# A change to a kernel

A Trainium2 kernel in raw Bass. Each change is traced through the code before it is run; then its result is given, and at the end why.

## The inputs

The reference program's inputs, by name, type and shape:

~~~text
x: float32 [4, 128, 512]
ctx_512: float32 [4, 2048, 256]
L0_xattn_Wq: float32 [512, 512]
L0_xattn_bq: float32 [512]
L0_xattn_Wk: float32 [256, 512]
L0_xattn_bk: float32 [512]
L0_xattn_Wv: float32 [256, 512]
L0_xattn_bv: float32 [512]
L0_attn_D: float32 [512]
L0_attn_Lambda_re: float32 [64]
L0_attn_Lambda_im: float32 [64]
L0_attn_log_dt: float32 [512]
L0_attn_W_re: float32 [512, 64]
L0_attn_W_im: float32 [512, 64]
L0_ffn_w_gate: float32 [512, 8]
L0_ffn_b_gate: float32 [8]
L0_ffn_W1: float32 [8, 512, 2048]
L0_ffn_b1: float32 [8, 2048]
L0_ffn_W2: float32 [8, 2048, 512]
L0_ffn_b2: float32 [8, 512]
~~~

## The kernel

This version passes the check below. Parts that the changes do not touch are left out, as marked.

~~~python
from contextlib import ExitStack
import concourse.bass as bass
from concourse import mybir
F32 = mybir.dt.float32
F32R = mybir.dt.float32r
I32 = mybir.dt.int32
U32 = mybir.dt.uint32
ALU = mybir.AluOpType
ACT = mybir.ActivationFunctionType
AX = mybir.AxisListType.X
P = 128
NB, LQ, D = 4, 128, 512
LK, DC = 2048, 256
NS = 64
NE, DM = 8, 2048
DCH, CCH, MCH = D // P, DC // P, DM // P
KCH = LK // P
NQ = 4
# ... lines 19 to 34 stand in the diff
TABLES = {}
_at = 0
for _name, _n in (("ident", P), ("ones", P), ("cos_f", P), ("sin_f", P), ("cos_t", P), ("sin_t", P),
                  ("pick", P + BL - 1), ("own", HG), ("token", NB), ("earlier", P), ("iota", P), ("blocks", NB), ("rank_e", NE),
                  ("before_e", (NE + 1) * NE)):
# ... lines 40 to 46 stand in the diff
T0, T1, T2, O_BANK = 4, 5, 6, 7
H_BANK, T_BANK, Y_BANK = (4, 5), (6, 7), 0
FILLS = [(S_BANK[d], ("wqk", d)) for d in range(DCH)]
FILLS += [((T0, T1, T2, O_BANK)[b], ("xnT", b)) for b in range(NB)] + [(S_BANK[3], ("bias",))]
# ... lines 51 to 72 left out
def perceiver_layer(nc, x, ctx, ctx_turned, wq_t, wkb_t, bkq, wv, bv, log_dt, w_ri, lam, d_skip,
                    w_gate, b_gate, w1, b1, w2, b2, times, tables, out):
    sorted_rows = nc.dram_tensor("sorted_rows", ((NB + 1) * P, D + 2), F32, kind="Internal").ap()
    with ExitStack() as stack:
        def sb(name, shape, dt=F32):
            return stack.enter_context(nc.sbuf_tensor(name, shape, dt))
        def sem(name):
            return stack.enter_context(nc.semaphore(name))
        bank = stack.enter_context(nc.psum_tensor("bank", [P, 8, 512], F32))
# ... lines 82 to 91 stand in the diff
        hbuf = sb("hbuf", [P, 1024])
        late = sb("late", [P, 5 * D])
        kfreq = late[:, 0:2 * D].rearrange("p (k h) -> p k h", k=2)
        wri = late[:, 2 * D:4 * D].rearrange("p (k h) -> p k h", k=2)
        dt_sb = late[:, 4 * D:5 * D]
        xs_t = late[:].rearrange("p (c n) -> p c n", c=DCH)
        small_at = next_at()
        small = sb("small", [P, 1024])
        tab = sb("tab", [P, TABLE_COLS])
        cols = sb("cols", [P, COLS])
# ... lines 102 to 105 left out
        ident, ones = table("ident"), table("ones")
# ... lines 107 to 131 left out
        def steps_of(first, last):
            return slice(HG * first, HG * last)
        wk_at = 4 * D - DCH * WK
        wk_sb = late[:, wk_at:4 * D].rearrange("p (e c) -> p e c", e=DCH)
        spectra = [[half[:, i * D:(i + 1) * D] for i in range(4)] for half in (work[:, 2048:4096], probs)]
        xn2_t = wri[:, 1, :].rearrange("p (c n) -> p c n", c=DCH)
        wv_sb = hbuf[:].rearrange("p (c n) -> p c n", c=CCH)
        round_v = small[:].rearrange("p (a h) -> p a h", h=D)
        by_group = small[:].rearrange("p (g n) -> p g n", n=2 * HG)
# ... lines 141 to 158 stand in the diff
        _next = [0]
        def col(n):
            _next[0] += n
            assert _next[0] <= COLS
            return cols[:, _next[0] - n:_next[0]]
        lam_c, decay, times_c = col(2), col(1), col(AH + BL + 3)
        step_l, phase_c = times_c[:, 0:AH + BL], times_c[:, AH + BL:]
        step_mag, step_ph = col(AH + BL), step_l
        bn6, mv = col(6), col(2 * NB)
        rstd, var_eps, m_half = col(NB), col(NB), col(NB)
        bkq_sb = col(2 * DCH).rearrange("p (e k) -> p e k", k=2)
        bkq_prod, bkq_sum = col(DCH), col(1)
        qbias, wqb, q_bk = col(3), col(DCH), col(NB)
        row_stats, nbias = col(2 * NB * NQ), col(NB)
        qmax, rsum = row_stats[:, 0:NB * NQ], row_stats[:, NB * NQ:]
# ... lines 174 to 179 stand in the diff
            return tab[:, rt0 + i:rt0 + i + n]
        lmax = route(0, 4)
        lsub = route(4, 32).rearrange("p (b e) -> p b e", e=NE)
# ... lines 183 to 187 left out
        prob = x_ext[:, :, D:D + 1].rearrange("p b o -> p (b o)")
# ... lines 189 to 191 left out
        nwin = tab[:, rt1 + 32:rt1 + 40]
# ... lines 193 to 201 left out
        win_i = icols[:, 0:NE + 1]
        off_i = icols[:, 9:17]
# ... lines 204 to 207 left out
        filled = [sem(f"bank{k}_filled") for k in range(8)]
        drained = [sem(f"bank{k}_drained") for k in range(8)]
        place_loaded = [sem(f"place{k}_loaded") for k in range(NSLOT)]
# ... lines 211 to 218 left out
        b2_loaded = [sem(f"b2_{i}_loaded") for i in range(NB2)]
# ... lines 220 to 232 left out
        xn1_ready, bkq_ready, rmax_ready = sem("xn1_ready"), sem("bkq_ready"), sem("rmax_ready")
        u_ready, xn2_ready = sem("u_ready"), sem("xn2_ready")
        xn2_hi_ready, xn2_lo_ready = sem("xn2_hi_ready"), sem("xn2_lo_ready")
# ... lines 236 to 254 stand in the diff
            b, n = FILL_NO[what]
            eng.wait_ge(filled[b], n)
        def after_read(eng, what):
            b, n = FILL_NO[what]
            eng.wait_ge(drained[b], n)
        def may_fill(eng, what):
            b, n = FILL_NO[what]
            if n > 1:
                eng.wait_ge(drained[b], n - 1)
            return bank[:, b, :]
        def did_fill(ins, what):
            ins.then_inc(filled[FILL_NO[what][0]], 1)
        def may_read(eng, what):
            after_fill(eng, what)
            return bank[:, FILL_NO[what][0], :]
        def did_read(ins, what):
            ins.then_inc(drained[FILL_NO[what][0]], 1)
        def sorted_tokens(eng, c, copy):
# ... lines 273 to 307 stand in the diff
            sp.dma_start(dt_sb, log_dt.partition_broadcast(P)).then_inc(params_loaded, 16)
            sp.dma_start(wk_sb, wkb_t.rearrange("(e p) c -> p e c", p=P)).then_inc(qk_loaded, 16)
            def load_wq(d):
                sp.dma_start(wq_sb[:, :, d * P:(d + 1) * P],
                             wq_t[:, d * P:(d + 1) * P].rearrange("(e p) c -> p e c", p=P)).then_inc(wq_loaded[d], 16)
            def load_x(b):
                sp.dma_start(x_sb[:, b, :], x[b * P:(b + 1) * P, :]).then_inc(x_loaded[b], 16)
# ... lines 315 to 322 left out
            sp.dma_start(tab[:], tables).then_inc(tab_loaded, 16)
            def load_turned(b):
                sp.dma_start(ctx_t[b], ctx_turned[b].rearrange("(c p) n -> p c n", p=P)) \
                    .then_inc(place_loaded[2 * (b % 2)], 16)
            def load_context(b):
                sp.dma_start(ring[:, 2 * (b % 2) + 1, :], ctx[b].rearrange("(p k) c -> p (k c)", p=P)) \
                    .then_inc(place_loaded[2 * (b % 2) + 1], 16)
            load_turned(0)
            load_context(0)
            sp.dma_start(wv_sb, wv.rearrange("(c p) n -> p c n", p=P)).then_inc(wv_loaded, 16)
# ... lines 333 to 335 left out
            sp.dma_start(wri, w_ri.rearrange("k n h -> n k h")).then_inc(wri_loaded, 16)
            sp.dma_start(d_sb, d_skip).then_inc(d_loaded, 16)
            after_fill(sp, ("s", 0, NQ - 1))
            load_turned(2)
            after_fill(sp, ("s", 1, NQ - 1))
            load_turned(3)
            after_fill(sp, ("pv", 0))
            load_context(2)
            after_fill(sp, ("pv", 1))
# ... lines 345 to 351 stand in the diff
                else:
                    src = w2[e].rearrange("(m p) n -> p m n", p=P)[:, (u - 2) * 8:(u - 1) * 8, :]
                    dst = place.rearrange("p (m n) -> p m n", m=8)
# ... lines 355 to 382 stand in the diff
            act.dma_start(lam_c, lam).then_inc(params_loaded, 16)
            act.dma_start(times_c, times).then_inc(params_loaded, 16)
            act.dma_start(bkq_sb, bkq.rearrange("(e p) k -> p e k", p=P)).then_inc(bkq_loaded, 16)
            act.dma_start(wg_sb[:], w_gate.rearrange("(c p) e -> p c e", p=P)).then_inc(gate_loaded, 16)
            act.dma_start(bg_sb[:], b_gate.partition_broadcast(P)).then_inc(gate_loaded, 16)
# ... lines 388 to 401 left out
            def a_sines(i):
                act.wait_ge(a_phase_ready, 2 * i + 2)
                sines = a_tab[:, :, steps_of(max(4 * i, 1), 4 * i + 4)]
                act.activation(sines, sines, ACT.Sin, scale=-TWO_PI).then_inc(a_sin_ready, 1)
            def b_sines(i):
                act.wait_ge(b_turned_ready, 2 * i + 2)
                sines = b_sin1[:, max(4 * i, 1):4 * i + 4, :]
                act.activation(sines, sines, ACT.Sin, scale=-TWO_PI).then_inc(b_sin_ready, 1)
                act.wait_ge(half_ready, 2)
                sines = b_sin2[:, max(4 * i, 1):4 * i + 4, :]
                act.activation(sines, sines, ACT.Sin, scale=-TWO_PI, bias=quarter).then_inc(b_sin_ready, 1)
# ... lines 413 to 436 left out
            def softmax_exp(b, j):
# ... lines 438 to 442 left out
                did_read(act.activation(probs[:, j * 512:(j + 1) * 512], src, ACT.Exp,
                                        bias=nbias[:, b:b + 1], accum_out=rsum[:, NQ * b + j:NQ * b + j + 1]),
# ... lines 445 to 450 left out
            def a_magnitudes(first, last):
                act.wait_ge(step_mag_ready, 1)
                for step in range(first, last):
# ... lines 454 to 457 left out
                    ins = act.activation(a_mags[i][:, :, steps_of(k, k + 1)], heads(dt_sb), ACT.Exp,
                                         scale=step_mag[:, step:step + 1])
# ... lines 460 to 524 left out
            act.activation(pick_r[:], table("pick"), ACT.Identity).then_inc(pick_ready, 1)
# ... lines 526 to 534 left out
            def rows_high(b):
                act.wait_ge(xn2_ready, b + 1)
                act.activation(xn2_hi[b], xn2[:, b, :], ACT.Identity).then_inc(xn2_hi_ready, 1)
# ... lines 538 to 540 left out
            after_fill(act, ("k3", 1))
            act.dma_start(b1_sb, b1).then_inc(bias_loaded, 16)
            act.wait_ge(lsub_ready, 1)
            act.activation(lexp, lsub, ACT.Exp).then_inc(lexp_ready, 1)
            act.wait_ge(windows_ready, 2)
            bounds = [act.value_load(win_i[0:1, e:e + 1], min_val=0, max_val=MAXW) for e in range(2)]
# ... lines 547 to 616 stand in the diff
            def link(ins):
                steps[0] += 1
                ins.then_inc(dve_step, 1)
                dve.wait_ge(dve_step, steps[0])
            dve.memset(m_half, -0.5).then_inc(half_ready, 1)
            dve.memset(quarter, TWO_PI / 4).then_inc(half_ready, 1)
            dve.wait_ge(dt_ready, 2)
            dve.tensor_scalar(step_mag, step_l, decay, -1.0, ALU.mult, ALU.mult).then_inc(step_mag_ready, 1)
            dve.tensor_scalar(step_ph, step_l, lam_c[:, 1:2], 1.0 / TWO_PI, ALU.mult, ALU.mult) \
                .then_inc(step_ph_ready, 1)
            def phases(turns, whole, n, ready):
# ... lines 628 to 631 left out
                dve.tensor_tensor(turns, whole, turns, ALU.subtract).then_inc(ready, 1)
            def a_phases(i):
                first, last = max(2 * i, 1), 2 * i + 2
                phases(a_tab[:, :, steps_of(first, last)], by_group[:, :, steps_of(0, last - first)], i + 1, a_phase_ready)
            def b_phases(i):
                first, last = max(2 * i, 1), 2 * i + 2
                phases(b_sin1[:, first:last, :], round_v[:, 0:last - first, :], AH // 2 + i + 1, b_phase_ready)
            def b_turned(i):
                dve.wait_ge(b_phase_ready, i + 1)
                dve.wait_ge(rows_sent, 32)
                here = b_sin1[:, max(2 * i, 1):2 * i + 2, :]
                dve.scalar_tensor_tensor(out=b_sin2[:, max(2 * i, 1):2 * i + 2, :], in0=here, scalar=-0.25, in1=here,
                                         op0=ALU.is_lt, op1=ALU.add).then_inc(b_turned_ready, 1)
# ... lines 645 to 669 left out
            dve.tensor_reduce(bkq_sum, bkq_prod, AX, ALU.add).then_inc(bkq_ready, 1)
# ... lines 671 to 691 left out
            def row_bias(b):
                link(dve.tensor_reduce(rmax, qmax[:, NQ * b:NQ * b + NQ], AX, ALU.max))
                link(dve.tensor_tensor(rmax_q, rmax, q_bk[:, b:b + 1], ALU.add))
                dve.tensor_tensor(nbias[:, b:b + 1], q_bk[:, b:b + 1], rmax_q, ALU.subtract).then_inc(rmax_ready, 1)
            def a_table(i):
# ... lines 697 to 699 left out
                rows = a_tab[:, :, steps_of(4 * i + first, 4 * i + 4)]
                dve.tensor_tensor(rows, rows, a_mags[i][:, :, steps_of(first, 4)], ALU.mult).then_inc(a_mags_used, 1)
# ... lines 702 to 709 left out
            def b_sum(i):
                rows = fine(i)
                return dve.tensor_tensor(b_sin1[:, rows, :], b_sin1[:, rows, :], b_sin2[:, rows, :], ALU.add)
            def b_table(i):
                rows = fine(i)
# ... lines 715 to 724 left out
                did_read(dve.tensor_tensor(dst, src[:, :, :, two, :], own, ALU.mult), ("k1", f))
# ... lines 726 to 735 left out
                did_read(dve.tensor_copy(k_time, src), ("k2",))
# ... lines 737 to 871 left out
            def rows_low(b):
                dve.wait_ge(xn2_hi_ready, b + 1)
                dve.wait_ge(xn2_ready, b + 1)
                dve.tensor_tensor(xn2_lo[b], xn2[:, b, :], xn2_hi[b], ALU.subtract).then_inc(xn2_lo_ready, 1)
# ... lines 876 to 893 left out
            dve.tensor_tensor(lsub, logits, per_e(lmax), ALU.subtract).then_inc(lsub_ready, 1)
# ... lines 895 to 898 left out
            for b in range(NB):
                link(dve.tensor_tensor(seq_before[:, b + 1, :], seq_before[:, b, :], seq_counts[:, b, :], ALU.add))
            counts = seq_before[:, NB, :]
            did_read(dve.tensor_tensor(slot_e, seq_before[:, 0:NB, :], ranks, ALU.add), ("route",))
# ... lines 903 to 909 stand in the diff
            link(dve.tensor_reduce(slot, slot_e, AX, ALU.add))
            link(dve.tensor_tensor(slot_k, slot.unsqueeze(2).to_broadcast([P, NB, NB]),
                                   table("blocks").unsqueeze(1).to_broadcast([P, NB, NB]), ALU.subtract))
            for b in range(NB):
                dve.tensor_tensor(onehot[:, b, :].rearrange("p (k s) -> p k s", k=NB),
                                  table("iota").unsqueeze(1).to_broadcast([P, NB, P]),
                                  slot_k[:, b, :].unsqueeze(2).to_broadcast([P, NB, P]), ALU.is_equal) \
                    .then_inc(onehot_ready, 1)
            link(dve.tensor_scalar(nwin, nwin, ROUND, None, ALU.add))
            link(dve.tensor_scalar(nwin, nwin, ROUND, None, ALU.subtract))
            link(dve.tensor_tensor(cum_prod, before, nwin.unsqueeze(1).to_broadcast([P, NE + 1, NE]), ALU.mult))
            link(dve.tensor_reduce(cum9, cum_prod, AX, ALU.add))
            dve.tensor_copy(win_i, cum9).then_inc(windows_ready, 1)
# ... lines 923 to 992 stand in the diff
                tiles = slice(0, NB) if k == 1 else slice((k - 2) % NB, (k - 2) % NB + 1)
                pool.wait_ge(var_ready, k)
                pool.tensor_tensor(rstd[:, tiles], var_eps[:, tiles], m_half[:, tiles], ALU.pow) \
# ... lines 996 to 999 left out
            for i in range(2):
                rows = slice(i * P // 2, (i + 1) * P // 2)
                pool.dma_start(sorted_rows[NB * P:, :][rows], pad_rows[rows]).then_inc(rows_sent, 16)
# ... lines 1003 to 1007 left out
            for b in range(NB):
                pool.wait_ge(xn1_ready, b + 1)
                pool.dma_start(x_sb[:, b, :], bv.partition_broadcast(P), accum_op=ALU.add).then_inc(bias_added_to[b], 16)
            for k in range(1, 2 * NB + 1):
                inverse_root(k + 1)
            pool.wait_ge(rows_ready, 2)
            pool.wait_ge(prob_ready, 1)
            for b in range(NB):
                pool.indirect_dma_start(sorted_rows, bass.IndirectOffsetOnAxis(ap=row_i[:, b:b + 1], axis=0),
# ... lines 1017 to 1041 stand in the diff
                return slice(c * P, (c + 1) * P)
            def keep_warm(n, row):
                for _ in range(n):
                    pe.matmul(bank[:, O_BANK, 0:row.shape[1]], row[:, 0:P], row, start=True, stop=True)
# ... lines 1046 to 1085 left out
            def scores(b, j):
                dst = may_fill(pe, ("s", b, j))
                if j == 0:
                    pe.wait_ge(place_loaded[2 * (b % 2)], 16 * (b // 2 + 1))
# ... lines 1090 to 1101 left out
            def probs_context(b, quarters=range(NQ)):
                for j in quarters:
                    if j == 0:
                        may_fill(pe, ("pv", b))
                        pe.wait_ge(place_loaded[2 * (b % 2) + 1], 16 * (b // 2 + 1))
# ... lines 1107 to 1119 left out
            def kernel_in_time():
# ... lines 1121 to 1124 left out
                pe.wait_ge(k_hi_ready, K1 // 2)
                for half in (k_hi, k_lo):
                    if half is k_lo:
                        pe.wait_ge(k_lo_ready, K1 // 2)
# ... lines 1129 to 1234 left out
            def sorting(c, batches):
                for b in batches:
                    dst = may_fill(pe, ("xs", c)) if b == 0 else bank[:, S_BANK[c], :]
                    pe.wait_ge(onehot_ready, b + 1)
                    pe.wait_ge(xn2_lo_ready, b + 1)
                    pe.matmul(dst, xn2_hi[b][:, col_slice(c)], onehot[:, b, :], start=b == 0, stop=False)
                    ins = pe.matmul(dst, xn2_lo[b][:, col_slice(c)], onehot[:, b, :], start=False, stop=b == NB - 1)
                if b == NB - 1:
                    did_fill(ins, ("xs", c))
# ... lines 1244 to 1287 stand in the diff
                pe.wait_ge(drained[b], FILL_COUNT[b])
# ... lines 1289 to 1307 stand in the diff
    def put(name, value):
        lo, hi = TABLES[name]
# ... lines 1310 to 1312 left out
    put("ident", np.eye(P))
# ... lines 1314 to 1370 left out
~~~

## The check

Each version is built for the chip and then run in the instruction-level simulator with its race detector on. The run must end, and the outputs must be finite and agree with the reference within bounds. A version can fail by a data race, a semaphore race, a deadlock, NaN or inf, wrong values, a read of memory that it has not written, or a refusal by the build. The simulator fills memory that was never written with NaN and refuses most reads of bytes that still belong to an earlier tile.

## Change 1, to the kernel above

~~~diff
--- before.py
+++ after.py
@@ -19,16 +19,15 @@
 KPQ = KCH // NQ
 AH, BL = 16, 8
 HG = P // AH
-MAXW = NE + (NB * LQ - NE) // P
-HB_CH = 4
+CT = 4
+TW = P // CT
+MAXW = NE + (NB * LQ - NE) // TW
 NB2 = 2
-NSLOT = 8
-NSPLIT = 4
-BLOCKS = (("h", 0), ("h", 1), ("h", 2), ("o", 0), ("h", 3), ("o", 1), ("o", 2), ("o", 3))
-PARTS = 2 * len(BLOCKS)
-WHOLE = (6, 14, 15)
-HALVED = PARTS - len(WHOLE)
+RING = 10
+NSLOT = RING + 1
 UNITS = 4
+HN = 1024 // CT
+HC = HN // P
 EPS = 1e-5
 ROUND = 1.5 * 2.0 ** 23
 TWO_PI = 6.283185307179586
@@ -40,7 +39,7 @@
     TABLES[_name] = (_at, _at + _n)
     _at += _n
 TABLE_COLS = _at
-COLS = 148
+COLS = 152
 K1 = 16
 WK = DC + 4
 S_BANK = [0, 1, 2, 3]
@@ -82,10 +81,12 @@
         def next_at():
             return -(-nc.sbuf_base // 32) * 32
         ring_at = next_at()
-        ring = sb("ring", [P, NSLOT + 2, 4096])
+        ring = sb("ring", [P, RING, 4096])
         x_ext = sb("x_ext", [P, NB, D + 2])
         x_sb = x_ext[:, :, 0:D]
-        x_rows_w = x_ext[:, 0, :]
+        x_rows_w = x_ext[0:TW, 0, :]
+        y_part = [x_ext[0:TW, k, 0:D] for k in (1, 2)]
+        y_sum = x_ext[0:TW, 3, 0:D]
         work_at = next_at()
         work = sb("work", [P, 4096])
         hbuf_at = next_at()
@@ -141,18 +142,16 @@
         pad_rows = work[:, 0:D + 2]
         k_time = small[:, 0:D]
         b1_sb = small[:, 0:NE * MCH].rearrange("p (e c) -> p e c", e=NE)
-        y_out = small[:, 512:1024]
-        b2_sb = [work[:, i * D:(i + 1) * D] for i in range(NB2)]
-        hid = [work[:, 2048 + i * D:2560 + i * D] for i in range(2)]
-        w_hi = nc.alloc_sbuf_tensor_at("w_hi", [P, NSPLIT, 2, 512], F32R, offset=ring_at + NSLOT * 16384)
-        w_lo = nc.alloc_sbuf_tensor_at("w_lo", [P, NSPLIT, 2, 512], F32R, offset=ring_at + (NSLOT + 1) * 16384)
-        x_hi = nc.alloc_sbuf_tensor_at("x_hi", [P, DCH, P], F32R, offset=work_at + 3072 * 4)
-        x_lo = nc.alloc_sbuf_tensor_at("x_lo", [P, DCH, P], F32R, offset=work_at + 3584 * 4)
+        xw = small[:, NE * MCH:NE * MCH + DCH * TW].rearrange("p (c n) -> p c n", c=DCH)
+        y_out = small[0:TW, 512:1024]
+        b2_sb = [tab[0:TW, P + i * D:P + (i + 1) * D] for i in range(NB2)]
+        hid = [hbuf[:, i * HN:(i + 1) * HN] for i in range(2)]
+        h_t = [hbuf[:, (2 + i) * HN:(3 + i) * HN].rearrange("p (c j n) -> p c j n", c=HC, j=CT) for i in range(2)]
+        w_hi = nc.alloc_sbuf_tensor_at("w_hi", [P, 4, 2, 512], F32R, offset=ring_at + 8 * 16384)
+        w_lo = nc.alloc_sbuf_tensor_at("w_lo", [P, 4, 2, 512], F32R, offset=ring_at + 9 * 16384)
         k_hi = w_hi[:].rearrange("p a b n -> p (a b) n")
         k_lo = nc.alloc_sbuf_tensor_at("k_lo", [P, BL, D], F32R, offset=ring_at + 6 * 16384)
         pick_r = nc.alloc_sbuf_tensor_at("pick_r", [P, P + BL - 1], F32R, offset=small_at + 512 * 4)
-        h_hi = nc.alloc_sbuf_tensor_at("h_hi", [P, 2, HB_CH, P], F32R, offset=hbuf_at)
-        h_lo = nc.alloc_sbuf_tensor_at("h_lo", [P, 2, HB_CH, P], F32R, offset=work_at + 1024 * 4)
         xn2_hi = [w_hi[:, 2 + b // 2, b % 2, :] for b in range(NB)]
         xn2_lo = [w_lo[:, 2 + b // 2, b % 2, :] for b in range(NB)]
         onehot = nc.alloc_sbuf_tensor_at("onehot", [P, NB, D], F32R, offset=work_at)
@@ -174,6 +173,7 @@
         rmax, rmax_q, rtot = col(1), col(1), col(1)
         quarter = col(1)
         spare = row_stats
+        row_prob, row_token, out_token = col(1)[0:TW], col(1)[0:TW].bitcast(U32), col(1)[0:TW].bitcast(U32)
         logits = tab[:, TABLES["pick"][0]:TABLES["pick"][0] + NB * NE].rearrange("p (b e) -> p b e", e=NE)
         rt0 = TABLES["cos_f"][0]
         def route(i, n):
@@ -236,19 +236,20 @@
         hot_ready, lsub_ready, lexp_ready = sem("hot_ready"), sem("lsub_ready"), sem("lexp_ready")
         windows_ready, rows_ready = sem("windows_ready"), sem("rows_ready")
         onehot_ready, pad_ready = sem("onehot_ready"), sem("pad_ready")
-        x_hi_ready, xw_ready = sem("x_hi_ready"), sem("xw_ready")
-        parts_used = sem("parts_used")
-        hi_ready, lo_ready = sem("hi_ready"), sem("lo_ready")
-        h_copied = [sem(f"h{p}_copied") for p in range(2)]
-        t_filled = [sem(f"t{p}_filled") for p in range(2)]
-        h_relu = [sem(f"h{p}_relu") for p in range(2)]
-        h_hi_ready = [sem(f"h{p}_hi_ready") for p in range(2)]
-        h_lo_ready = [sem(f"h{p}_lo_ready") for p in range(2)]
-        y_copied, y_added, rows_sent = sem("y_copied"), sem("y_added"), sem("rows_sent")
+        xw_ready = sem("xw_ready")
+        stages_done = sem("stages_done")
+        h_copied = [sem(f"h{s}_copied") for s in range(2)]
+        t_filled = [sem(f"t{s}_filled") for s in range(2)]
+        h_biased = [sem(f"h{s}_biased") for s in range(2)]
+        h_relu = [sem(f"h{s}_relu") for s in range(2)]
+        y_moved, y_part_ready, y_summed = sem("y_moved"), sem("y_part_ready"), sem("y_summed")
+        y_ready, rows_sent = sem("y_ready"), sem("rows_sent")
         sorted_sent, prob_ready = sem("sorted_sent"), sem("prob_ready")
-        x_rows_loaded, x_rows_ready = sem("x_rows_loaded"), sem("x_rows_ready")
+        x_rows_loaded, x_rows_used = sem("x_rows_loaded"), sem("x_rows_used")
         def weight_place(j):
-            return (0, 2, 1, 3, 4, 5, 7, 6)[j % NSLOT]
+            return (0, 2, 1, 3, 4, 5, 7, 6, 8, 9, 10)[j % NSLOT]
+        def weight_room(j):
+            return ring[:, weight_place(j), :] if weight_place(j) < RING else work[:]
         def weight_count(j):
             return j // NSLOT + (3 if weight_place(j) < NB else 1)
         def after_fill(eng, what):
@@ -273,35 +274,12 @@
             src = may_read(eng, ("xs", c))
             did_read(copy(xs_t[:, c, 0:NB * P], src), ("xs", c))
         def window_row(offset, i):
-            return nc.s_assert_within(offset + i * P, 0, NB * P,
+            return nc.s_assert_within(offset + i * TW, 0, NB * P,
                                       skip_runtime_bounds_check_because="windows cover only the tokens there are")
-        def unit_of(e, n):
-            what, i = BLOCKS[n // 2]
-            return UNITS * e + (0 if what == "h" else 2) + i // 2
-        def weight_part(e, n):
-            what, i = BLOCKS[n // 2]
-            g = n % 2
-            half = ring[:, weight_place(unit_of(e, n)), :]
-            if what == "h":
-                half = half.rearrange("p (d m) -> p d m", d=DCH)
-                return half[:, 2 * g:2 * g + 2, (i % 2) * 512:(i % 2 + 1) * 512]
-            m = HB_CH * (i % 2) + 2 * g
-            return half.rearrange("p (m n) -> p m n", m=8)[:, m:m + 2, :]
-        def wait_block(eng, w, what, i):
-            back = i < 0
-            n = 2 * BLOCKS.index((what, i % 4)) + 2
-            eng.wait_ge(parts_used, PARTS * w + n + (0 if back else PARTS))
-        def halved(n):
-            return n + 1 - len([m for m in WHOLE if m <= n])
-        def block_may_copy(eng, p, w, k):
-            wait_block(eng, w, "h", 2 * k + p)
-            if p == 0 or k == 1:
-                eng.wait_ge(h_lo_ready[p], 2 * w + k + 1 if p == 0 else w + 2)
-            before = 2 * k + p - 2
-            if not {2 * BLOCKS.index(("o", before % 4)) + g for g in range(2)}.isdisjoint(WHOLE):
-                wait_block(eng, w, "o", before)
-        def block_may_relu(eng, p, w, k):
-            eng.wait_ge(t_filled[p], 2 * w + k + 2)
+        def first_layer(e, s):
+            return weight_room(UNITS * e + s).rearrange("p (d m) -> p d m", d=DCH)
+        def second_layer(e, s):
+            return weight_room(UNITS * e + 2 + s).rearrange("p (m n) -> p m n", m=8)
         block = stack.enter_context(nc.Block())
         @block.sync
         def _(sp):
@@ -345,7 +323,7 @@
             load_context(3)
             def load_unit(j):
                 e, u = divmod(j, UNITS)
-                place = ring[:, weight_place(j), :]
+                place = weight_room(j)
                 if u < 2:
                     src = w1[e].rearrange("(d p) m -> p d m", p=P)[:, :, u * 1024:(u + 1) * 1024]
                     dst = place.rearrange("p (d m) -> p d m", d=DCH)
@@ -355,28 +333,29 @@
                 sp.dma_start(dst, src).then_inc(place_loaded[weight_place(j)], 16)
             for j in range(NSLOT):
                 after_fill(sp, (("s", 2, NQ - 1), ("s", 3, NQ - 1), ("pv", 2), ("pv", 3), ("k1", K1 - 1), ("k1", K1 - 1),
-                                ("k1", K1 - 1), ("k2",))[j])
+                                ("k1", K1 - 1), ("k2",), ("xs", DCH - 1), ("xs", DCH - 1),
+                                ("xs", DCH - 1))[j])
                 load_unit(j)
             sp.wait_ge(windows_ready, 1)
+            sp.wait_ge(rows_ready, 2)
+            sp.wait_ge(prob_ready, 1)
             last = [sp.value_load(win_i[0:1, e + 1:e + 2], min_val=0, max_val=MAXW) for e in range(NE)]
             def load_b2(e):
-                sp.dma_start(b2_sb[e % NB2], b2[e].partition_broadcast(P)).then_inc(b2_loaded[e % NB2], 16)
+                sp.dma_start(b2_sb[e % NB2], b2[e].partition_broadcast(TW)).then_inc(b2_loaded[e % NB2], 16)
             def next_b2(e):
-                sp.wait_ge(y_added, last[e] + 1)
+                sp.wait_ge(x_rows_used, last[e] + 1)
                 sp.wait_ge(b2_loaded[e % NB2], 16 * (e // NB2 + 1))
                 load_b2(e + NB2)
-            after_fill(sp, ("xs", DCH - 1))
             for e in range(NB2):
                 load_b2(e)
             for j in range(NSLOT, NE * UNITS):
                 e, u = divmod(j - NSLOT, UNITS)
                 if u == 0 and e > 0:
                     next_b2(e - 1)
-                block = BLOCKS.index(("h" if u < 2 else "o", 2 * (u % 2) + 1))
-                sp.wait_ge(parts_used, PARTS * last[e] + 2 * block + 2)
+                sp.wait_ge(stages_done, UNITS * last[e] + u + 1)
                 sp.wait_ge(place_loaded[weight_place(j)], 16 * (weight_count(j) - 1))
                 load_unit(j)
-            for e in range((NE * UNITS - NSLOT) // UNITS - 1, NE - NB2):
+            for e in range((NE * UNITS - 1 - NSLOT) // UNITS, NE - NB2):
                 next_b2(e)
         @block.scalar
         def _(act):
@@ -547,70 +526,39 @@
             offset = act.value_load(off_i[0:1, 0:1], min_val=0, max_val=NB * P)
             for c in range(0, DCH, 2):
                 sorted_tokens(act, c, lambda dst, src: act.activation(dst, src, ACT.Identity))
-            def split_high(e, w, n):
-                unit = unit_of(e, n)
-                act.wait_ge(place_loaded[weight_place(unit)], 16 * weight_count(unit))
-                act.wait_ge(parts_used, PARTS * (w + 1) + n - NSPLIT + 1)
-                if n == 2:
-                    after_fill(act, ("xs", DCH - 1))
-                act.activation(w_hi[:, n % NSPLIT, :, :], weight_part(e, n), ACT.Identity).then_inc(hi_ready, 1)
-            def outputs_copy(w):
-                act.wait_ge(parts_used, PARTS * w + PARTS)
-                act.wait_ge(rows_sent, 16 * w + 16)
+            def load_rows(first_row, w):
+                act.wait_ge(x_rows_used, w + 1)
                 act.wait_ge(sorted_sent, 16 * NB)
-                act.wait_ge(x_rows_ready, w + 1)
-                act.activation(y_out, bank[:, Y_BANK, :], ACT.Identity, scale=x_rows_w[:, D:D + 1]).then_inc(y_copied, 1)
-            def block_copy(w, k):
-                block_may_copy(act, 0, w, k)
-                act.activation(hid[0], bank[:, H_BANK[0], :], ACT.Identity).then_inc(h_copied[0], 1)
-            def block_relu(e, w, k):
-                block_may_relu(act, 0, w, k)
-                for i in range(HB_CH):
-                    m = 2 * HB_CH * k + i
-                    ins = act.activation(hid[0][:, i * P:(i + 1) * P], bank[:, T_BANK[0], i * P:(i + 1) * P], ACT.Relu,
-                                         bias=b1_sb[:, e, m:m + 1])
-                ins.then_inc(h_relu[0], 1)
-            def block_high(w, i):
-                p, k = i % 2, i // 2
-                act.wait_ge(h_relu[p], 2 * w + k + 2)
-                wait_block(act, w, "o", i - 2 if p == 0 else i - 4)
-                act.activation(h_hi[:, p, :, :], hid[p].rearrange("p (m s) -> p m s", m=HB_CH), ACT.Identity) \
-                    .then_inc(h_hi_ready[p], 1)
+                act.dma_start(x_rows_w, sorted_rows[bass.ds(first_row, TW), :]).then_inc(x_rows_loaded, 16)
+            def outputs_moved(w):
+                act.wait_ge(stages_done, UNITS * w + UNITS)
+                act.wait_ge(sorted_sent, 16 * NB)
+                for k in range(1, CT):
+                    act.wait_ge(y_summed, CT * w + (k + 1 if k < CT - 1 else CT + 2))
+                    act.activation(y_part[(k - 1) % 2], bank[k * TW:(k + 1) * TW, Y_BANK, :], ACT.Identity) \
+                        .then_inc(y_part_ready, 1)
+            def hidden_copied(w, s):
+                act.wait_ge(stages_done, UNITS * w + UNITS + 1 + s)
+                act.activation(hid[s], bank[:, H_BANK[s], 0:HN], ACT.Identity).then_inc(h_copied[s], 1)
             act.wait_ge(bias_loaded, 16)
             act.wait_ge(rows_sent, 32)
+            for c in range(DCH):
+                after_read(act, ("xs", c))
+            act.wait_ge(pad_ready, 1)
             for e in range(NE):
                 if e > 0:
                     bounds.append(act.value_load(win_i[0:1, e + 1:e + 2], min_val=0, max_val=MAXW))
                     offset = act.value_load(off_i[0:1, e:e + 1], min_val=0, max_val=NB * P)
                 with act.If(bounds[e] < bounds[e + 1]):
                     with act.Fori(bounds[e], bounds[e + 1]) as w:
-                        split_high(e, w, 0)
-                        for c in range(DCH):
-                            after_read(act, ("xs", c))
-                        act.wait_ge(pad_ready, 1)
-                        x_win = xs_t[:, :, bass.ds(window_row(offset, w - bounds[e]), P)]
-                        act.activation(x_hi[:], x_win, ACT.Identity).then_inc(x_hi_ready, 1)
-                        for n in range(1, 4):
-                            split_high(e, w, n)
-                        outputs_copy(w)
-                        for n in range(4, 6):
-                            split_high(e, w, n)
-                        block_copy(w, 0)
-                        for n in (7,):
-                            split_high(e, w, n)
-                        block_relu(e, w, 0)
-                        block_high(w, 0)
-                        for n in range(8, 10):
-                            split_high(e, w, n)
-                        block_high(w, 1)
-                        for n in range(10, 12):
-                            split_high(e, w, n)
-                        block_copy(w, 1)
-                        for n in range(12, 14):
-                            split_high(e, w, n)
-                        block_relu(e, w, 1)
-                        block_high(w, 2)
-            outputs_copy(bounds[NE])
+                        first_row = window_row(offset, w - bounds[e])
+                        act.wait_ge(stages_done, UNITS * w + 2)
+                        act.activation(xw, xs_t[:, :, bass.ds(first_row, TW)], ACT.Identity).then_inc(xw_ready, 1)
+                        outputs_moved(w)
+                        load_rows(first_row, w)
+                        hidden_copied(w, 0)
+                        hidden_copied(w, 1)
+            outputs_moved(bounds[NE])
         @block.vector
         def _(dve):
             steps = [0]
@@ -903,7 +851,7 @@
             before = table("before_e").rearrange("p (e f) -> p e f", f=NE)
             link(dve.tensor_tensor(cum_prod, before, counts.unsqueeze(1).to_broadcast([P, NE + 1, NE]), ALU.mult))
             link(dve.tensor_reduce(off9, cum_prod, AX, ALU.add))
-            dve.tensor_scalar(nwin, counts, P / 2 - 0.5, 1.0 / P, ALU.add, ALU.mult)
+            dve.tensor_scalar(nwin, counts, TW / 2 - 0.5, 1.0 / TW, ALU.add, ALU.mult)
             after_read(dve, ("route",))
             link(dve.tensor_tensor(slot_e, slot_e, off9[:, 0:NE].unsqueeze(1).to_broadcast([P, NB, NE]), ALU.add))
             link(dve.tensor_tensor(slot_e, slot_e, hot, ALU.mult))
@@ -923,70 +871,58 @@
             dve.tensor_copy(off_i, off9[:, 0:NE]).then_inc(windows_ready, 1)
             dve.tensor_copy(row_i, slot).then_inc(rows_ready, 1)
             dve.tensor_copy(token, table("token")).then_inc(rows_ready, 1)
-            one_ahead = [*h_copied, *t_filled, *h_relu, *h_lo_ready, y_added, x_rows_ready]
-            for i, s in enumerate(one_ahead + PARTS * [parts_used]):
+            one_ahead = [x_rows_used] + UNITS * [stages_done] + CT * [y_summed]
+            for i, s in enumerate(one_ahead):
                 dve.memset(spare[:, i:i + 1], 0.0).then_inc(s, 1)
             dve.wait_ge(lexp_ready, 1)
             link(dve.tensor_reduce(psum_e, lexp, AX, ALU.add))
             dve.reciprocal(prob, psum_e).then_inc(prob_ready, 1)
             dve.memset(xs_t[:, :, NB * P:], 0.0).then_inc(pad_ready, 1)
             dve.wait_ge(windows_ready, 2)
-            bounds = [dve.value_load(win_i[0:1, 0:1], min_val=0, max_val=MAXW)]
-            bounds.append(dve.value_load(win_i[0:1, 1:2], min_val=0, max_val=MAXW))
-            offset = dve.value_load(off_i[0:1, 0:1], min_val=0, max_val=NB * P)
+            bounds = [dve.value_load(win_i[0:1, e:e + 1], min_val=0, max_val=MAXW) for e in range(2)]
             for c in range(1, DCH, 2):
                 sorted_tokens(dve, c, dve.tensor_copy)
             dve.wait_ge(bias_loaded, 16)
-            def block_copy(w, k):
-                block_may_copy(dve, 1, w, k)
-                dve.tensor_copy(hid[1], bank[:, H_BANK[1], :]).then_inc(h_copied[1], 1)
-            def block_relu(e, w, k):
-                block_may_relu(dve, 1, w, k)
-                for i in range(HB_CH):
-                    m = HB_CH * (2 * k + 1) + i
-                    ins = dve.tensor_scalar(hid[1][:, i * P:(i + 1) * P], bank[:, T_BANK[1], i * P:(i + 1) * P],
-                                            b1_sb[:, e, m:m + 1], 0.0, ALU.add, ALU.max)
-                ins.then_inc(h_relu[1], 1)
-            def block_low(w, i):
-                p, k = i % 2, i // 2
-                dve.wait_ge(h_hi_ready[p], 2 * w + k + 1 if p == 0 else w + 1)
-                dve.tensor_tensor(h_lo[:, p, :, :], hid[p].rearrange("p (m s) -> p m s", m=HB_CH), h_hi[:, p, :, :],
-                                  ALU.subtract).then_inc(h_lo_ready[p], 1)
-            def low_part(e, w, n):
-                dve.wait_ge(hi_ready, HALVED * w + halved(n))
-                dve.tensor_tensor(w_lo[:, n % NSPLIT, :, :], weight_part(e, n), w_hi[:, n % NSPLIT, :, :],
-                                  ALU.subtract).then_inc(lo_ready, 1)
-            def bias_added(e, w):
+            def hidden_relu(e, w, s):
+                bias = b1_sb[:, e, 8 * s:8 * s + 8].rearrange("p (j c) -> p c j", j=CT).unsqueeze(3)
+                dve.wait_ge(t_filled[s], w + 1)
+                src = bank[:, T_BANK[s], 0:HN].rearrange("p (c j n) -> p c j n", c=HC, j=CT)
+                dve.tensor_tensor(h_t[s], src, bias.to_broadcast([P, HC, CT, TW]), ALU.add).then_inc(h_biased[s], 1)
+                dve.wait_ge(h_biased[s], w + 1)
+                dve.tensor_scalar(h_t[s], h_t[s], 0.0, None, ALU.max).then_inc(h_relu[s], 1)
+            def outputs_summed(w):
+                dve.wait_ge(rows_sent, 16 * w + 16)
+                dve.tensor_copy(out_token, row_token)
+                for k in range(CT):
+                    dve.wait_ge(y_summed, CT * w + CT + k)
+                    if k == 0:
+                        dve.wait_ge(stages_done, UNITS * w + UNITS)
+                        src = bank[0:TW, Y_BANK, :]
+                    else:
+                        dve.wait_ge(y_part_ready, (CT - 1) * w + k)
+                        src = y_part[(k - 1) % 2]
+                    dve.scalar_tensor_tensor(out=y_out if k == CT - 1 else y_sum, in0=src, scalar=row_prob, in1=y_sum,
+                                             op0=ALU.mult, op1=ALU.add).then_inc(y_summed, 1)
+            def rows_biased(e, w):
+                dve.wait_ge(y_summed, CT * w + 2 * CT)
                 dve.wait_ge(x_rows_loaded, 16 * w + 16)
                 dve.wait_ge(b2_loaded[e % NB2], 16 * (e // NB2 + 1))
-                dve.scalar_tensor_tensor(out=x_rows_w[:, 0:D], in0=b2_sb[e % NB2], scalar=x_rows_w[:, D:D + 1],
-                                         in1=x_rows_w[:, 0:D], op0=ALU.mult, op1=ALU.add).then_inc(x_rows_ready, 1)
+                dve.tensor_copy(row_prob, x_rows_w[:, D:D + 1])
+                dve.tensor_copy(row_token, x_rows_w[:, D + 1:D + 2].bitcast(U32))
+                dve.scalar_tensor_tensor(out=y_sum, in0=b2_sb[e % NB2], scalar=x_rows_w[:, D:D + 1],
+                                         in1=x_rows_w[:, 0:D], op0=ALU.mult, op1=ALU.add).then_inc(x_rows_used, 1)
             for e in range(NE):
                 if e > 0:
                     bounds.append(dve.value_load(win_i[0:1, e + 1:e + 2], min_val=0, max_val=MAXW))
-                    offset = dve.value_load(off_i[0:1, e:e + 1], min_val=0, max_val=NB * P)
                 with dve.If(bounds[e] < bounds[e + 1]):
                     with dve.Fori(bounds[e], bounds[e + 1]) as w:
-                        x_win = xs_t[:, :, bass.ds(window_row(offset, w - bounds[e]), P)]
-                        low_part(e, w, 0)
-                        dve.wait_ge(x_hi_ready, w + 1)
-                        dve.tensor_tensor(x_lo[:], x_win, x_hi[:], ALU.subtract).then_inc(xw_ready, 1)
-                        for n in (1, 2, 3, 4, 5, 7):
-                            low_part(e, w, n)
-                        block_copy(w, 0)
-                        block_low(w, 0)
-                        block_relu(e, w, 0)
-                        for n in range(8, 10):
-                            low_part(e, w, n)
-                        block_low(w, 1)
-                        for n in range(10, 12):
-                            low_part(e, w, n)
-                        block_copy(w, 1)
-                        for n in range(12, 14):
-                            low_part(e, w, n)
-                        block_low(w, 2)
-                        block_relu(e, w, 1)
-                        bias_added(e, w)
+                        dve.wait_ge(x_rows_used, w + 1)
+                        outputs_summed(w)
+                        hidden_relu(e, w, 0)
+                        hidden_relu(e, w, 1)
+                        rows_biased(e, w)
+            dve.wait_ge(x_rows_used, bounds[NE] + 1)
+            outputs_summed(bounds[NE])
         @block.gpsimd
         def _(pool):
             def inverse_root(k):
@@ -1017,25 +953,13 @@
                                         x_ext[:, b, :], None).then_inc(sorted_sent, 16)
             pool.wait_ge(sorted_sent, 16 * NB)
             pool.wait_ge(windows_ready, 2)
-            bounds = [pool.value_load(win_i[0:1, 0:1], min_val=0, max_val=MAXW)]
-            for e in range(NE):
-                bounds.append(pool.value_load(win_i[0:1, e + 1:e + 2], min_val=0, max_val=MAXW))
-                offset = pool.value_load(off_i[0:1, e:e + 1], min_val=0, max_val=NB * P)
-                with pool.If(bounds[e] < bounds[e + 1]):
-                    with pool.Fori(bounds[e], bounds[e + 1]) as w:
-                        first_row = window_row(offset, w - bounds[e])
-                        pool.wait_ge(y_copied, w + 1)
-                        pool.wait_ge(rows_sent, 16 * w + 32)
-                        pool.dma_start(x_rows_w, sorted_rows[bass.ds(first_row, P), :]).then_inc(x_rows_loaded, 16)
-                        pool.wait_ge(x_rows_ready, w + 2)
-                        pool.wait_ge(y_copied, w + 2)
-                        pool.tensor_tensor(y_out, y_out, x_rows_w[:, 0:D], ALU.add).then_inc(y_added, 1)
-                        pool.wait_ge(y_added, w + 2)
-                        pool.tensor_tensor(rstd, m_half, m_half, ALU.mult)
-                        pool.indirect_dma_start(out, bass.IndirectOffsetOnAxis(ap=x_rows_w[:, D + 1:D + 2].bitcast(U32), axis=0),
-                                                y_out, None, bounds_check=NB * LQ - 1, oob_is_err=False) \
-                            .then_inc(rows_sent, 16)
-            pool.wait_ge(rows_sent, 16 * bounds[NE] + 32)
+            windows = pool.value_load(win_i[0:1, NE:NE + 1], min_val=0, max_val=MAXW)
+            with pool.Fori(0, windows) as w:
+                pool.wait_ge(y_summed, CT * w + 3 * CT)
+                pool.wait_ge(rows_sent, 16 * w + 32)
+                pool.indirect_dma_start(out, bass.IndirectOffsetOnAxis(ap=out_token, axis=0), y_out, None,
+                                        bounds_check=NB * LQ - 1, oob_is_err=False).then_inc(rows_sent, 16)
+            pool.wait_ge(rows_sent, 16 * windows + 32)
         @block.tensor
         def _(pe):
             def col_slice(c):
@@ -1244,44 +1168,38 @@
             for batches in (range(0, 2), range(2, NB)):
                 for c in range(DCH):
                     sorting(c, batches)
-            def products(e, w, what, i, dst, rows, start, stop, low_rows, high_rows):
-                for g in range(2):
-                    n = 2 * BLOCKS.index((what, i)) + g
-                    if n in WHOLE:
-                        unit = unit_of(e, n)
+            def hidden(e, w, s, chunks):
+                unit = UNITS * e + s
+                for d in chunks:
+                    if d == 0:
                         pe.wait_ge(place_loaded[weight_place(unit)], 16 * weight_count(unit))
-                        terms = [(hid[i % 2][:, col_slice(2 * g + c)], weight_part(e, n)[:, c, :]) for c in range(2)]
-                    else:
-                        high_rows()
-                        pe.wait_ge(hi_ready, HALVED * w + halved(n))
-                        terms = [(rows(x, 2 * g + c), part[:, n % NSPLIT, c, :])
-                                 for x, part in ((0, w_hi), (1, w_hi), (0, w_lo)) for c in range(2)]
-                    for q, (kept, moved) in enumerate(terms):
-                        if n not in WHOLE and q == 2:
-                            low_rows()
-                        if n not in WHOLE and q == 4:
-                            pe.wait_ge(lo_ready, HALVED * w + halved(n))
-                        ins = pe.matmul(dst, kept, moved,
-                                        start=start and g == 0 and q == 0, stop=stop and g == 1 and q == len(terms) - 1)
-                    ins.then_inc(parts_used, 1)
-            def hidden(e, w, i):
-                p, k = i % 2, i // 2
-                pe.wait_ge(h_copied[p], 2 * w + k + 1)
-                products(e, w, "h", i, bank[:, H_BANK[p], :], lambda x, d: (x_hi, x_lo)[x][:, d, :], True, True,
-                         lambda: pe.wait_ge(xw_ready, w + 1), lambda: pe.wait_ge(x_hi_ready, w + 1))
-            def turn_hidden(w, i):
-                p, k = i % 2, i // 2
-                pe.wait_ge(h_copied[p], 2 * w + k + 2)
-                pe.wait_ge(h_relu[p], 2 * w + k + 1)
-                for c in range(HB_CH):
-                    ins = pe.transpose(bank[:, T_BANK[p], col_slice(c)], hid[p][:, col_slice(c)], ident)
-                ins.then_inc(t_filled[p], 1)
-            def output(e, w, i):
-                p, k = i % 2, i // 2
-                low = 2 * w + k + 2 if p == 0 else w + 2
-                pe.wait_ge(h_relu[p], 2 * w + k + 2)
-                products(e, w, "o", i, bank[:, Y_BANK, :], lambda x, c: (h_hi, h_lo)[x][:, p, c, :], i == 0, i == 3,
-                         lambda: pe.wait_ge(h_lo_ready[p], low), lambda: pe.wait_ge(h_hi_ready[p], low - 1))
+                        if s == 0:
+                            pe.wait_ge(xw_ready, w + 1)
+                    for j in range(CT):
+                        ins = pe.matmul(bank[j * TW:(j + 1) * TW, H_BANK[s], 0:HN], xw[:, d, :],
+                                        first_layer(e, s)[:, d, j * HN:(j + 1) * HN], start=d == 0, stop=d == DCH - 1)
+                if d == DCH - 1:
+                    ins.then_inc(stages_done, 1)
+            def turn_hidden(w, s):
+                pe.wait_ge(h_copied[s], w + 1)
+                for c in range(HC):
+                    ins = pe.transpose(bank[:, T_BANK[s], col_slice(c)], hid[s][:, col_slice(c)], ident)
+                ins.then_inc(t_filled[s], 1)
+            def output(e, w, s, chunks):
+                unit = UNITS * e + 2 + s
+                for c in chunks:
+                    if c == 0:
+                        pe.wait_ge(place_loaded[weight_place(unit)], 16 * weight_count(unit))
+                        pe.wait_ge(h_relu[s], w + 1)
+                        if s == 0:
+                            pe.wait_ge(y_summed, CT * w + CT + 1)
+                            pe.wait_ge(y_part_ready, (CT - 1) * w + CT - 1)
+                    for j in range(CT):
+                        ins = pe.matmul(bank[j * TW:(j + 1) * TW, Y_BANK, :], h_t[s][:, c, j, :],
+                                        second_layer(e, s)[:, HC * j + c, :],
+                                        start=s == 0 and c == 0, stop=s == 1 and c == HC - 1)
+                if c == HC - 1:
+                    ins.then_inc(stages_done, 1)
             pe.wait_ge(windows_ready, 2)
             bounds = [pe.value_load(win_i[0:1, e:e + 1], min_val=0, max_val=MAXW) for e in range(NE + 1)]
             for b in range(8):
@@ -1289,19 +1207,14 @@
             for e in range(NE):
                 with pe.If(bounds[e] < bounds[e + 1]):
                     with pe.Fori(bounds[e], bounds[e + 1]) as w:
-                        hidden(e, w, 0)
-                        hidden(e, w, 1)
+                        hidden(e, w, 0, (0, 1, 2, 3))
+                        hidden(e, w, 1, (0, 1))
                         turn_hidden(w, 0)
-                        hidden(e, w, 2)
+                        hidden(e, w, 1, (2, 3))
+                        output(e, w, 0, (0,))
                         turn_hidden(w, 1)
-                        pe.wait_ge(y_copied, w + 1)
-                        output(e, w, 0)
-                        hidden(e, w, 3)
-                        turn_hidden(w, 2)
-                        output(e, w, 1)
-                        turn_hidden(w, 3)
-                        output(e, w, 2)
-                        output(e, w, 3)
+                        output(e, w, 0, (1,))
+                        output(e, w, 1, (0, 1))
 def shape_tables():
     import numpy as np
     t = np.zeros((P, TABLE_COLS), np.float32)
~~~

### Trace

1. Hunks in order.
- Constants: `CT = 4`, `TW = 32`, `MAXW` per 32 rows, `NSLOT = 11`, `HN = 256`, `HC = 2`; `COLS` 152.
- `ring` has `RING` (10) places; `x_rows_w`, `y_part`, `y_sum` lie in `x_ext[0:32]`.
- `xw`, `y_out` in `small`; `b2_sb` in `tab`; `hid`, `h_t` in `hbuf`; `x_hi`, `x_lo`, `h_hi` and `h_lo` go.
- New columns `row_prob, row_token, out_token`; semaphores exchanged; the eleventh weight place is `work`.
- sp: three more loads, new waits. act: `load_rows`, `outputs_moved`, `hidden_copied`. dve: new initial increments, `hidden_relu`, `outputs_summed`, `rows_biased`. pool: only scatters. pe: column tiles of 32 tokens.

2. Sizes. `ring` was `NSLOT + 2` = 10 places and stays 10. Semaphores: eleven names go, eight come, `place_loaded` gains three, so the count is unchanged. The printed `col` calls add up to 144, and the three new ones fit under 152 unless left-out calls take more than 5; the old limit of 148 left them 4 at most.

3. Window count. `counts` goes through (c + 15.5)/32 and rounding: c = 0 gives 0.484→0, 32 gives 1.48→1, 33 gives 1.52→2. The largest sum is 8 + 504//32 = 23 = `MAXW`. Reads of `xs_t` end by 543, below 640.

4. Weight places. Places 0 to 3 had two loads, hence `3`; places 8, 9 and 10 start at 1. Units 8 to 10 wait for `("xs", DCH - 1)`, filled by the last sorting matmul. The skill's tensor-engine page says matmuls complete in program order, so `xn2_hi`, `xn2_lo` and `onehot` have been read. For j = 11, sp waits `stages_done >= 4*last[0] + 1`: with four initial increments and four per window, that is hidden stage 0 of expert 0's last window. j = 31 gives e = 5, u = 0; the tail loop runs e = 5, loading b2 row 7. Consistent.

5. Initial increments. Could PE increment `stages_done` before DVE's four memsets end? PE needs `xw_ready`; act reaches `xw` after `pad_ready`, incremented by a later DVE instruction. Ordered.

6. PE stages. Each of four outputs starts at partition 32j, a legal column tile; `start=d == 0` clears one quadrant of one bank, so the j groups do not disturb each other. Features: unit s, tile j, chunk c is 8s + 2j + c, matching `second_layer(e, s)[:, HC * j + c, :]` and the bias view `(j c) -> p c j`. Transposed layout (j n) agrees with `h_t`. `h_t` is rewritten only after `t_filled[s] >= w + 1`, which PE reaches after the earlier outputs. The Y bank is refilled after `y_summed >= 4w + 5` and `y_part_ready >= 3w + 3`, which are exactly sum 0 and three moves.

7. `y_part` has two places for three moves. Move 3 waits 4w + 6, sum 1 of this round: right. Move 1 waits 4w + 2, while the place was last read by sum 3 of the former round, value 4w + 4. Does anything else order it? Act also waits `stages_done >= 4w + 4`; that needs `h_relu`, which DVE issues after all four sums in its strict queue. Closed by `pe.wait_ge(h_relu[s], w + 1)`.

8. Round ends. `outputs_summed(W)` brings `y_summed` to 4W + 8; pool's trip W-1 waits 4(W-1) + 12 = 4W + 8. `rows_sent >= 16w + 16` at w = 2 needs the scatter of trip 0, which waits 12, reached after round 1. No cycle.

9. `b2_sb` overwrites `tab` columns 128 to 1151 on 32 partitions. sp waits for `rows_ready` 2 and `prob_ready`, after DVE's printed table reads. The location of `icols` is left out, so whether later `value_load`s are hit cannot be settled here.

10. Round 0 of `outputs_summed`. It is a dry round: nothing has been computed, yet it runs. Who writes its operands?
- `dve.tensor_copy(out_token, row_token)`: `row_token` is written only in `rows_biased`, which runs after `outputs_summed(0)`.
- `scalar_tensor_tensor(out=... y_sum, in0=src, scalar=row_prob, in1=y_sum, ...)`: `row_prob` is also written only by `rows_biased`.
- The new initialisation loop writes `spare[:, 0:9]`, i.e. `row_stats`, a different `col` slice. `m_half` and `quarter` are set singly, and no printed line sets all of `cols`.
So at w = 0, k = 0 the scalar is a never-written byte pattern, NaN. The old code took its scale from `x_rows_w[:, D:D+1]`, which `prob` had filled; the moved read lost that.
y_sum becomes NaN on partitions 0 to 31, then through k = 1, 2, and k = 3 writes NaN into `y_out`. `rows_biased(0)` later overwrites `y_sum`, and pool's first scatter follows round 1, so NaN in `y_out` itself is not sent. It does appear on the way.

11. The same instruction: `y_sum` is `x_ext[0:TW, 3, 0:D]`, a source of pool's scatter of `x_ext[:, b, :]` for b = 3. DVE's waits before k = 0 are `x_rows_used >= 1`, `rows_sent >= 16`, `y_summed >= 4` and `stages_done >= 4`, all met by memsets and the padding DMAs. Act waits for `sorted_sent` before `y_part`, but k = 0 does not wait on `y_part_ready`. Nothing printed orders that DVE write after the DMA's read. If the write wins, NaN enters `sorted_rows` too. A second exposure: DVE reads bank 0, quadrant 0 with no wait for act's `("xs", 0)` read, and the skill's PSUM page counts two reads there as a collision.

12. Other operands: one PSUM input per DVE instruction; patterns of three free dims; act moves 32 partitions from starts 32, 64, 96 to 0. Nothing printed is illegal.

13. Weighing. Two faults meet in the first `scalar_tensor_tensor` of round 0: a NaN scalar, present on every schedule, and an unordered overwrite of a scatter's source, also unordered by any wait, though its visible damage depends on timing. The NaN is the one no schedule avoids, so it is forecast first, with the data race close behind.

Verdict before the run: it produces NaN or inf (chance of passing: 7 in 100).

### Result

The version read memory that it had not written, or went out of bounds.

~~~text
RuntimeError: Attempt to read data for sbuf tensor cols (id: 13) accessed memory that's uninitialized
~~~

## Trying a fix

Step 10 found it: the uninitialised bytes in `cols` are `row_token` and `row_prob`, read by `outputs_summed(0)`. Both need finite starts; zero makes the dry products zero. Step 11's two unordered accesses get waits: `sorted_sent` before `y_sum` is overwritten, `("xs", 0)` before bank 0 is read.

~~~diff
--- before.py
+++ after.py
@@ -174,5 +174,6 @@
         quarter = col(1)
         spare = row_stats
-        row_prob, row_token, out_token = col(1)[0:TW], col(1)[0:TW].bitcast(U32), col(1)[0:TW].bitcast(U32)
+        row_cols = col(3)[0:TW]
+        row_prob, row_token, out_token = row_cols[:, 0:1], row_cols[:, 1:2].bitcast(U32), row_cols[:, 2:3].bitcast(U32)
         logits = tab[:, TABLES["pick"][0]:TABLES["pick"][0] + NB * NE].rearrange("p (b e) -> p b e", e=NE)
         rt0 = TABLES["cos_f"][0]
@@ -872,4 +873,5 @@
             dve.tensor_copy(row_i, slot).then_inc(rows_ready, 1)
             dve.tensor_copy(token, table("token")).then_inc(rows_ready, 1)
+            link(dve.memset(row_cols, 0.0))
             one_ahead = [x_rows_used] + UNITS * [stages_done] + CT * [y_summed]
             for i, s in enumerate(one_ahead):
@@ -884,4 +886,6 @@
                 sorted_tokens(dve, c, dve.tensor_copy)
             dve.wait_ge(bias_loaded, 16)
+            dve.wait_ge(sorted_sent, 16 * NB)
+            after_read(dve, ("xs", 0))
             def hidden_relu(e, w, s):
                 bias = b1_sb[:, e, 8 * s:8 * s + 8].rearrange("p (j c) -> p c j", j=CT).unsqueeze(3)
~~~

`link` completes the memset before any read, and the column total is unchanged. Round 0 then adds zero times finite data, and its `y_out` is never scattered. The new waits cannot form a cycle: the scatters need `rows_ready` and `prob_ready`, already incremented, and act's `xs` reads precede its loops. The remaining risk is `b2_sb` over `tab`, if `icols` or another late operand lies there, or a further fault hidden behind the stopped round. Chance of passing: 72 in 100.

The patched version passed the check.

The run confirms that the zeroed columns cure the refused read. Before DVE's first dry sum the patch also waits for all the sorted scatters and for act's read of bank 0. Nothing printed gave either order before, but neither wait was tested alone, so neither is proven necessary by the run. The worry about `icols` rested on left-out lines and did not show. The patched version was not run on a chip.

## Why change 1 failed

The rule is the check's: a version can fail by a read of memory that it has not written. Before the change the former window's probability was read from `x_rows_w[:, D:D + 1]`, which held `prob` before the first window; the new columns `row_prob` and `row_token` have no writer before `rows_biased(0)`.

On a chip the stale columns alone should do no harm (not run): `rows_biased(0)` rewrites `y_sum`, `row_prob` and `row_token`, and Pool's first scatter waits for `y_summed` 12, after round 1 has rewritten `out_token` and `y_out`. The overwrite of the sorted rows is a separate hazard.

The trace in hindsight. The cause was reached, but the forecast named NaN as the result, while the run was refused at the read. Step 10 decided it.

False, step 13: "The NaN is the one no schedule avoids, so it is forecast first"; the refused read comes first, most likely at the copy of `row_token` quoted in step 10, so the NaN is never reached. For the same reason step 10's "y_sum becomes NaN on partitions 0 to 31" did not happen in the run.

Step 2's fit under 152 follows from the old limit it quotes: at most 144 + 4 + 3 = 151. Step 9's `icols` rests on left-out lines. Step 11's two accesses, the overwrite of the scatter's source and the bank 0 read, are not settled by the message. The patched version orders both, and its pass does not show that the check would have refused either.

To carry over. When a pipelined loop runs its finishing stage once before any data exists and a change touches that stage, list every operand of the dry round and find its first writer. A new column that DVE reads and whose only writer comes later in the same trip is refused at its first read, before any NaN can spread.
